# A change to a kernel

A Trainium2 kernel in raw Bass. Each change is traced through the code before it is run; then its result is given, and at the end why.

## The inputs

From the reference program:

~~~python
kernel_name = 'mk_early_fusion_d1_tok_img512_r4_ea23ac'
~~~

The reference program's inputs, by name, type and shape:

~~~text
x: float32 [32, 3, 224, 224]
txt: float32 [32, 77, 128]
L0_tok_w: float32 [128, 768]
L0_tok_b: float32 [128]
L0_attn_w_qkv: float32 [384, 128]
L0_attn_b_qkv: float32 [384]
L0_attn_w_pre: float32 [8, 8]
L0_attn_w_post: float32 [8, 8]
L0_attn_w_out: float32 [128, 128]
L0_attn_b_out: float32 [128]
L0_ffn_Wg: float32 [128, 8]
L0_ffn_W1: float32 [8, 128, 512]
L0_ffn_b1: float32 [8, 512]
L0_ffn_W2: float32 [8, 512, 128]
L0_ffn_b2: float32 [8, 128]
L0_ffn_ln_g: float32 [128]
L0_ffn_ln_b: float32 [128]
L0_ffn_out_g: float32 [128]
L0_ffn_out_b: float32 [128]
~~~

## The kernel

This version passes the check below. Parts that the changes do not touch are left out, as marked.

~~~python
import numpy as np
import concourse.bass as bass
from concourse import mybir
from contextlib import ExitStack
B, C, IMG, P16 = 32, 3, 224, 16
HP = IMG // P16
TXT, D, NH, DH = 77, 128, 8, 16
NE, FH = 8, 512
NPATCH = HP * HP
N = NPATCH + TXT
R = NPATCH // 2
NT = 3
NV = N + N % 2
NP = NT * R
FULL = N // 128
RT = N - FULL * 128
NR = 2
HR = NH // NR
RM = HR * RT
MQ = FULL * 128
NU = NH + 1
# ... lines 22 to 25 left out
FC = FH // 128
EPS = 1e-5
ROW = D + 2 * NE
TT = 256
TH = TT // 128
REGION = B * N + TT
TILES = (2 * B * N + NE * (TT - 1)) // TT
TILES += -TILES % 4
DUMMY = NE * REGION
EB = 4
UP = 4
# ... lines 37 to 58 left out
def early_fusion_kernel(nc, x, txt, w_tok, w_qkvr, small_in, w1, b2, w2, rope, tail, tiota,
# ... lines 60 to 64 left out
    with ctx:
        def sb(name, shape, dt=f32):
            return ctx.enter_context(nc.sbuf_tensor(name, shape, dt))
# ... lines 68 to 70 left out
        part, at = {}, 0
        for name, (rows_, shape) in SMALL.items():
            size = int(np.prod(shape))
            part[name] = small[0:rows_, at:at + size]
# ... lines 75 to 77 left out
            at += size
        (bqk, bv, wpre, wpostc, wpost, wout, bout, btok, wgate, lng, lnb, outg, outb, idn, b1c, iot, cst, trf, own,
         fold) = (part[name] for name in SMALL)
        wtok = sb("wtok", [KP, QP, D])
# ... lines 82 to 88 stand in the diff
        w2s = sb("w2s", [128, NE * FC * D])
        b2hl = sb("b2hl", [128, NE * D], f32r)
        cosT = sb("cosT", [D, 2, NP])
# ... lines 92 to 101 left out
        stage = sb("stage", [128, 2, 2048])
# ... lines 103 to 112 left out
        xnT = sb("xnT", [D, NP])
        xnR = sb("xnR", [D, HR, RT])
# ... lines 115 to 129 stand in the diff
        nmax = sb("nmax", [128, NU, 2])
        esum = sb("esum", [128, NU, 2])
        rsum = sb("rsum", [128, NU, 2])
        E = sb("E", [128, EB, 2, NW])
        ER = sb("ER", [RM, 2, NW])
        EK = sb("EK", [128, NR, 2, HR, RT])
        EO = sb("EO", [RM, 2, NR, HR, RT])
        AT = sb("AT", [128, NH, FULL, N])
        ATR = sb("ATR", [RM, NR, N])
        bvs = sb("bvs", [D, 2])
        oT = sb("oT", [D, NP])
# ... lines 141 to 170 left out
        cnt = sb("cnt", [1, NE])
        cni = sb("cni", [1, 2, NE], i32)
# ... lines 173 to 185 stand in the diff
        du = sb("du", [128, UP, TH, 1], u32)
        OT = arena[:, UP * TH * ROW:UP * TH * (ROW + D)].rearrange("p (u h d) -> p u h d", u=UP, h=TH)
        w = NT * D
        def parts(buf, count, size, at=0):
            flat = buf[:, at:at + count * size]
            return [flat[:, i * size:(i + 1) * size].rearrange("p (t d) -> p t d", t=NT) for i in range(count)]
        res = parts(stage[0:R].rearrange("p a n -> p (a n)"), UP, 2 * w)
        RES = [a.rearrange("p t (k d) -> p t k d", k=2) for a in res]
# ... lines 194 to 199 left out
        PS = ctx.enter_context(nc.psum_tensor("PS", [128, 8, 512], f32))
        TB, ACC, MA, MB = 4, 5, 6, 7
        acc = PS[:, ACC, 0:N]
# ... lines 203 to 209 stand in the diff
            out1 out2 out3 in0 in1 in2 in3 nr3 y3 t3 rstd3 rstd3_steps carried residual3 c3 g3 fin st0 st1 st2 st3"""
        S = {n: sem(n) for n in names.split()}
        block = ctx.enter_context(nc.Block())
        def below(b, n):
            return isinstance(b, int) and b < n
# ... lines 215 to 218 left out
        def behind(i, u, lag, has):
            if u < lag:
                return (i - 1, u - lag + NU) if has["res"] else None
            return (i, u - lag) if has["attn"] else None
        def ahead_of(i, u, lead, has):
            if u + lead < NU:
                return (i, u + lead) if has["attn"] else None
            return (i + 1, u + lead - NU) if has["emb"] else None
# ... lines 227 to 238 left out
        def slots(eng, total, stages, by_expert=()):
            ahead = [a for a, _ in stages]
            def expert(t):
                return eng.value_load(tab[0:1, 0, bass.ds(t, 1)], min_val=0, max_val=NE - 1)
            def peeled(s):
                for a, stage_ in stages:
                    if 0 <= s + a < total:
                        stage_(s + a, (s + a) % UP, *([expert(s + a)] if stage_ in by_expert else []))
            for s in range(-max(ahead), 2 * UP):
                peeled(s)
            halves = []
            for h in range(2):
                need = {u + a for a, stage_ in stages if stage_ in by_expert for u in (2 * h, 2 * h + 1)}
                if need:
                    first, count = min(need), max(need) - min(need) + 1
                    regs = [eng.alloc_register(f"expert{h}{n}") for n in range(count)]
                    halves.append((first, regs, {first + n: bass.RuntimeValue.of_register_unchecked(
                        r, min_val=0, max_val=NE - 1) for n, r in enumerate(regs)}))
            def load_experts(h, s):
                if halves:
                    first, regs, _ = halves[h]
                    eng.reg_load(regs, tab[0:1, 0, bass.ds(s + first, len(regs))])
            load_experts(0, 2 * UP)
            with eng.Fori(2 * UP, total - 2 * UP + 1, UP) as s:
                for u in range(UP):
                    if u == 0:
                        load_experts(1, s)
                    if u == 2:
                        load_experts(0, s + UP)
                    for a, stage_ in stages:
                        stage_(s + (u + a), (u + a) % UP,
                               *([halves[u // 2][2][u + a]] if stage_ in by_expert else []))
            for s in range(total - UP, total - min(ahead)):
                peeled(s)
        @block.sync
        def _(sp):
# ... lines 275 to 292 left out
            def step(i, par, has):
                if has["load"]:
                    load(i + 2, par)
                if has["res"]:
                    sp.wait_ge(S["h1"], i)
# ... lines 298 to 303 left out
            _, ends = nc.values_load_multi_w_load_instructions(basu[0:1, :], engines=[sp.engine], min_val=0,
                                                               max_val=DUMMY - TT)
# ... lines 306 to 312 left out
            def load_tile(t, u):
                row = sp.value_load(tab[0:1, 1, bass.ds(t, 1)], min_val=0, max_val=DUMMY)
                if not below(t, UP):
                    sp.wait_ge(S["xT_ps"], t - UP + 1)
                    sp.wait_ge(S["cols"], t - UP + 1)
# ... lines 318 to 320 left out
            for u in range(UP):
                sp.wait_ge(S[f"out{u}"], 16 * TH * (TILES // UP))
            sp.wait_ge(S["kept_h"], 16 * B)
            def load_image(k, p):
                if not below(k, UP):
                    sp.wait_ge(S["fin"], k - UP + 1)
                rows = results[bass.ds(k * N, N), :]
                sp.dma_start(res[p][:, 0:2], rows[0:NPATCH, :].rearrange("(t p) w -> p t w", t=2)
                             ).then_inc(S[f"in{p}"], 16)
                sp.dma_start(res[p][0:TXT, 2], rows[NPATCH:N, :]).then_inc(S[f"in{p}"], 16)
                sp.dma_start(H3[p], h1_dram[k].rearrange("p (t d) -> p t d", t=NT)).then_inc(S[f"in{p}"], 16)
            def store(k, p):
# ... lines 333 to 335 left out
                sp.dma_start(out[k, NPATCH:N, :], fin[p][0:TXT, 2, :]).then_inc(S[f"st{p}"], 16)
# ... lines 337 to 340 left out
        def _(pool):
# ... lines 342 to 360 left out
            g_.tensor_scalar(wpre[:], wpre[:], DH ** -0.5, None, ALU.mult).then_inc(S["setup_gpsimd"], 1)
            def carry_wait(c):
                return g_.tensor_tensor(holdp[:, c:c + 1], epsT[:, 0:1], epsT[:, 0:1], ALU.add)
            def norm1(b):
                pool.wait_ge(S["stats1"], b + 1)
                g_.tensor_tensor(rs1[:], mv1[:, :, 1], epsT[:], ALU.add).then_inc(S["rstd1_steps"], 1)
                pool.wait_ge(S["rstd1_steps"], b + 1)
                g_.tensor_tensor(rs1[:], rs1[:], mhalf[:], ALU.pow).then_inc(S["rstd1"], 1)
            def hb(b, par):
# ... lines 370 to 372 left out
                if not below(b, 2):
                    pool.wait_ge(S["h1"], b - 1)
                g_.tensor_tensor(HB[:, par], H0[:], bout[:].unsqueeze(1).broadcast_to([R, NT, D]),
                                 ALU.add).then_inc(S["hb"], 1)
            def rope_add(b, par, n):
# ... lines 378 to 397 stand in the diff
                pool.wait_ge(S["recip"], NU * i + u + 1)
                r, h = (u - 1) // HR, (u - 1) % HR
                if h == 0 and not below(i, 1):
                    pool.wait_ge(S["probsT_ps"], rest_no(i - 1, r) + 1)
                g_.tensor_tensor(EK[:, r, :, h], E[:, (u - 1) % EB, :, MQ:N],
                                 rsum[:, u].unsqueeze(2).broadcast_to([128, 2, RT]), ALU.mult).then_inc(S["rest"], 1)
            def norm2(b):
# ... lines 405 to 408 left out
                g_.tensor_tensor(tv2[:, 0], mv2[:, :, 1], epsT[:], ALU.add).then_inc(st, 1)
# ... lines 410 to 413 left out
                g_.tensor_tensor(tv2[:, 1], mv2[:, :, 1], nr2[:, 0], ALU.mult).then_inc(st, 1)
                pool.wait_ge(st, 6 * b + 3)
                g_.tensor_tensor(nr2[:, 1], nm2[:], mone[:], ALU.mult).then_inc(S["rstd2"], 1)
                g_.tensor_tensor(tv2[:, 2], tv2[:, 1], nr2[:, 0], ALU.mult).then_inc(st, 1)
                pool.wait_ge(st, 6 * b + 4)
                g_.tensor_tensor(tv2[:, 0], tv2[:, 2], epsT[:], ALU.add).then_inc(st, 1)
                pool.wait_ge(st, 6 * b + 5)
                g_.tensor_tensor(rr2[:], tv2[:, 0], mhalf[:], ALU.pow).then_inc(st, 1)
            def shares(j):
                st = S["share_steps"]
                pool.wait_ge(S["gap_exp"], j + 1)
                g_.tensor_tensor(ed1[:], ed[:], one3[:], ALU.add).then_inc(st, 1)
# ... lines 426 to 428 left out
                g_.tensor_tensor(cf[:, 1, :], ed[:], cf[:, 0, :], ALU.mult).then_inc(st, 1)
            def both_masks(j):
                st = S["share_steps"]
                pool.wait_ge(S["masks"], j + 1)
                g_.tensor_tensor(msb[:], mk[:, 0], mk[:, 1], ALU.add).then_inc(S["both"], 1)
                g_.tensor_tensor(ms[:], mk[:, 0], mk[:, 1], ALU.add).then_inc(st, 1)
# ... lines 435 to 438 left out
                g_.tensor_tensor(dd[:], ms[:], tokb[:], ALU.mult).then_inc(st, 1)
            def routed_columns(j, par):
# ... lines 441 to 444 left out
                g_.tensor_scalar(tokb[:], tokb[:], 2.0 * N, None, ALU.add).then_inc(S["routed_cols"], 1)
            def scatter(j, par, k):
                if k == 0:
                    pool.wait_ge(S["slots"], j + 1)
                    pool.wait_ge(S["xhat"], j + 1)
                    carry_wait(par)
                for t in range(NT):
                    rows = R if t < 2 else TXT
                    g_.indirect_dma_start(
                        out=routed, out_offset=bass.IndirectOffsetOnAxis(ap=slu[0:rows, par, k, t:t + 1], axis=0),
                        in_=xr[0:rows, par, t, :], in_offset=None).then_inc(S[f"scat{par}"], 16)
# ... lines 456 to 461 left out
            def step(i, par, has):
                for u in range(NU):
# ... lines 464 to 472 stand in the diff
                    if u == 5 and has["res"]:
                        norm2(i - 1)
                    if u == 6:
                        if has["emb"]:
                            rope_add(i + 1, 1 - par, 0)
                            rest_queries(i + 1, 1 - par)
                        if has["rout"]:
                            shares(i - 2)
                    if u == 7:
                        if has["emb"]:
                            rope_add(i + 1, 1 - par, 1)
# ... lines 484 to 489 stand in the diff
            scatter(B - 1, 1, 0)
            scatter(B - 1, 1, 1)
            def scatter_out(t, u):
# ... lines 493 to 497 left out
                for h in range(TH):
                    g_.indirect_dma_start(
                        out=results.rearrange("n (k d) -> (n k) d", k=2),
                        out_offset=bass.IndirectOffsetOnAxis(ap=du[:, u, h, :], axis=0), in_=OT[:, u, h, :],
                        in_offset=None, bounds_check=2 * B * N - 1, oob_is_err=False).then_inc(S[f"out{u}"], 16)
# ... lines 503 to 507 left out
            def norm3(k, p):
# ... lines 509 to 511 left out
                g_.tensor_tensor(rs3[:, p], mv3[:, p, :, 1], epsT[:], ALU.add).then_inc(st, 1)
# ... lines 513 to 515 left out
                g_.tensor_tensor(nm3[:, p], nm3[:, p], rs3[:, p], ALU.mult).then_inc(S["rstd3"], 1)
            slots(pool, B, [(0, norm3), (0, residual3)])
        @block.scalar
        def _(act):
# ... lines 520 to 522 left out
            for a in range(2):
                act.dma_start(stage[:, a, :], w1[:, a * 2048:(a + 1) * 2048]).then_inc(S["w1_loaded"], 16)
            for dst, src in ((w2s, w2), (tio, tiota), (tailt, tail)):
                act.dma_start(dst[:], src).then_inc(S["w2_loaded"], 16)
            def q_hi(i, par, g):
                act.wait_ge(S["qk_sb"], 2 * i + 1)
                if below(i, 1) and g == 0:
                    act.wait_ge(S["setup_gpsimd"], 5)
                if g >= QR:
# ... lines 532 to 544 stand in the diff
                    if below(i, 1):
                        act.wait_ge(S["setup_gpsimd"], 4)
                    else:
                        act.wait_ge(S["probsT_ps"], turn_no(i - 1, 0) + 1)
                        act.wait_ge(S["own"], i)
                elif u > EB or not below(i, 1):
                    old = (i, u - EB) if u > EB else (i - 1, u - EB + NH)
                    act.wait_ge(S["probsT_ps"], turn_no(*old) + 1)
                    act.wait_ge(S["rest"], NH * old[0] + old[1])
                for t in range(2):
                    rows, bank = (RM, ER[:, t, 0:N]) if u == 0 else (128, E[:, (u - 1) % EB, t, 0:N])
                    nc.scalar.activation(bank, PS[0:rows, 2 * ((par + u) % 2) + t, 0:N], ACT.Exp,
                                         bias=nmax[0:rows, u, t:t + 1], accum_out=esum[0:rows, u, t:t + 1]
                                         ).then_inc(S["exp"], 1)
            def scaled(i, u):
                act.wait_ge(S["recip"], NU * i + u + 1)
                if u == 0:
                    for t in range(2):
                        last = nc.scalar.activation(ER[:, t, 0:N], ER[:, t, 0:N], ACT.Copy,
                                                    scale=rsum[0:RM, 0, t:t + 1])
# ... lines 565 to 567 left out
                last.then_inc(S["probs_act"], 1)
            def probsT(i, u):
                act.wait_ge(S["probsT_ps"], turn_no(i, u) + 1)
                if u == 0:
                    if not below(i, 1):
                        act.wait_ge(S["av_ps"], NH * i)
                    nc.scalar.copy(AT[:, :, :, MQ:N].rearrange("p g c q -> p c g q"),
                                   PS[:, TB, 0:FULL * NH * RT].rearrange("p (c g q) -> p c g q", c=FULL, g=NH)
                                   ).then_inc(S["probsT_sb"], 1)
                else:
                    if not below(i, 1):
                        act.wait_ge(S["av_ps"], NH * (i - 1) + u)
                    nc.scalar.copy(AT[:, u - 1, :, 0:MQ], PS[:, TB, :].rearrange("p (c q) -> p c q", c=FULL)
                                   ).then_inc(S["probsT_sb"], 1)
            def restT(i, r):
                act.wait_ge(S["probsT_ps"], rest_no(i, r) + 1)
                if not below(i, 1):
                    act.wait_ge(S["av_rest"], NR * (i - 1) + r + 1)
                nc.scalar.copy(ATR[:, r, :], PS[0:RM, TB, 0:N]).then_inc(S["probsT_sb"], 1)
            def attn_out(i):
                act.wait_ge(S["av_rest"], NR * (i + 1))
                if below(i, 1):
                    act.wait_ge(S["setup_gpsimd"], 4)
                else:
                    act.wait_ge(S["proj_ps"], i)
                nc.scalar.copy(oT[:, 0:N], acc).then_inc(S["attn_sb"], 1)
            def normedT(b):
# ... lines 595 to 597 left out
                nc.scalar.copy(xnR[:], PS[:, MA, MQ:N].unsqueeze(1).broadcast_to([D, HR, RT]))
                nc.scalar.copy(xnT[:], PS[:, MA, 0:NP]).then_inc(S["xnT_sb"], 1)
            def x2_T(j):
                act.wait_ge(S["x2T_ps"], j + 1)
                if not below(j, 1):
# ... lines 603 to 613 stand in the diff
                    act.wait_ge(S["xhat"], j)
                for t in range(NT):
                    last = nc.scalar.activation(y2[:, t, :], H1[:, t, :], ACT.Identity, bias=nr2[:, 1, t:t + 1],
                                                scale=nr2[:, 0, t:t + 1])
                last.then_inc(S["y2"], 1)
            def xhat(j, par):
                act.wait_ge(S["y2"], j + 1)
                act.wait_ge(S["rstd2_steps"], 6 * j + 6)
                if not below(j, 2):
                    act.wait_ge(S[f"scat{par}"], 48 * (j - par))
                for t in range(NT):
# ... lines 625 to 640 stand in the diff
                        scaled(*before)
# ... lines 642 to 647 stand in the diff
                        restT(head[0], head[1] // HR - 1)
                    if u == 0 and has["rout"]:
# ... lines 650 to 667 stand in the diff
                if not below(t, 2):
                    act.wait_ge(S["hidden_ps"], 2 * (t - 1))
                nc.scalar.copy(xhi[:, u % 2], PS[:, u % 2, 0:TT]).then_inc(S["x_hi"], 1)
            def gelu(t, u, e):
                if not below(t, 2):
                    act.wait_ge(S["out_ps"], t - 1)
                for c in range(FC):
                    if c % 2 == 0:
                        act.wait_ge(S["hidden_ps"], 2 * t + c // 2 + 1)
                    at = (c % 2) * TT
                    last = nc.scalar.activation(GT[:, u % 2, c], PS[:, 2 + 2 * (u % 2) + c // 2, at:at + TT],
                                                ACT.Gelu_apprx_tanh, bias=b1f[:, bass.ds(e * FC + c, 1)])
# ... lines 680 to 682 left out
            def normed3(k, p):
# ... lines 684 to 687 left out
                for t in range(NT):
                    last = nc.scalar.activation(Y3[p][:, t], H3[p][:, t], ACT.Identity, bias=nr3[:, p, 1, t:t + 1],
                                                scale=nr3[:, p, 0, t:t + 1])
                last.then_inc(S["y3"], 1)
            def scale3(k, p):
                act.wait_ge(S["rstd3"], k + 1)
                for t in range(NT):
                    last = nc.scalar.activation(T3[p][:, t], T3[p][:, t], ACT.Identity, bias=nm3[:, p, t:t + 1],
                                                scale=rs3[:, p, t:t + 1])
# ... lines 697 to 699 left out
        def _(dve):
# ... lines 701 to 709 left out
            v.tensor_tensor(bias2[1][:], bias[:], bias2[0][:].bitcast(f32), ALU.subtract).then_inc(S["bias_lo"], 1)
            dve.wait_ge(S["small_weights"], 16)
            v.tensor_copy(trb[:], trf[:])
            v.tensor_reduce(bvs[:, 0:1], wpostc[:], AX.X, ALU.add).then_inc(S["bv_sum"], 1)
            dve.wait_ge(S["bv_sum"], 1)
            v.tensor_tensor(bvs[:, 1:2], bvs[:, 0:1], bv[:], ALU.mult).then_inc(S["bv_cols"], 1)
# ... lines 716 to 725 left out
            def token_stats(b):
# ... lines 727 to 731 left out
                v.tensor_tensor(H0[:, 0:2, :], PS[0:R, MA, 0:2 * D].rearrange("p (t d) -> p t d", t=2),
                                btok[:].unsqueeze(1).broadcast_to([R, 2, D]), ALU.add).then_inc(S["h0"], 1)
# ... lines 734 to 744 left out
            def rope_mul(b, n):
                for m, (dst, bank) in enumerate(((rc, MA), (rsn, MB))):
                    dve.wait_ge(S["qk_ps"], 4 * b + 2 * n + m + 1)
                    if m == 0 and not below(b, 1):
                        dve.wait_ge(S["qk_sb"], 2 * b - 1 + n)
                    v.scalar_tensor_tensor(dst[:, n, :], PS[:, bank, 0:NP], bqk[:, 2 * n + m:2 * n + m + 1],
                                           cosT[:, m, :], ALU.add, ALU.mult).then_inc(S["rope"], 1)
            def values(b, par, half):
                dve.wait_ge(S["v_ps"], b + 1)
                h0, h1 = half * HR, (half + 1) * HR
                if not below(b, 2):
                    dve.wait_ge(S["av_ps"], NH * (b - 1))
                    dve.wait_ge(S["av_rest"], NR * (b - 1))
                v.tensor_tensor(VP[:, par, h0:h1],
                                PS[:, MA, 0:MQ].rearrange("p (c d) -> p c d", c=FULL).unsqueeze(1).broadcast_to(
                                    [128, HR, FULL, D]),
                                wpost[:, h0:h1, :].unsqueeze(2).broadcast_to([128, HR, FULL, D]), ALU.mult
                                ).then_inc(S["vp"], 1)
# ... lines 763 to 780 stand in the diff
                v.reciprocal(rsum[0:rows, u], esum[0:rows, u]).then_inc(S["recip"], 1)
            def head_probs(i, u):
                dve.wait_ge(S["recip"], NU * i + u + 1)
                tile = E[:, (u - 1) % EB, 0, 0:MQ]
                v.tensor_scalar(tile, tile, rsum[:, u, 0:1], None, ALU.mult).then_inc(S["probs"], 1)
            def own_keys(i, par):
                dve.wait_ge(S["probs_act"], NU * i + 1)
                if not below(i, 2):
                    dve.wait_ge(S["probsT_ps"], rest_no(i - 2, NR - 1) + 1)
                for r in range(NR):
                    last = v.tensor_tensor(EO[:, par, r], ER[:, r, MQ:N].unsqueeze(1).broadcast_to([RM, HR, RT]),
                                           own[:], ALU.mult)
                last.then_inc(S["own"], 1)
            def head_max(i, par, u):
                dve.wait_ge(S["scores_ps"], NU * i + u + 1)
                rows, b0 = RM if u == 0 else 128, 2 * ((par + u) % 2)
                v.tensor_reduce(nmax[0:rows, u], PS[0:rows, b0:b0 + 2, 0:N], AX.X, ALU.max, negate=True
                                ).then_inc(S["max"], 1)
            def residual(j, par):
                dve.wait_ge(S["proj_ps"], j + 1)
# ... lines 801 to 804 left out
                v.tensor_tensor(H1[:], PS[0:R, MB, 0:NT * D].rearrange("p (t d) -> p t d", t=NT), HB[:, par],
                                ALU.add).then_inc(S["h1"], 1)
                dve.wait_ge(S["h1"], j + 1)
# ... lines 808 to 815 left out
            def top(j):
# ... lines 817 to 822 left out
                v.tensor_tensor(dl[:], m8[:, :, 1], m8[:, :, 0], ALU.subtract).then_inc(S["logit_gap"], 1)
# ... lines 824 to 826 left out
            def experts(j):
# ... lines 828 to 836 left out
                v.tensor_tensor(mk[:], eq[:], cst[:, 0:2], ALU.mult).then_inc(S["masks"], 1)
            def places(j, par):
# ... lines 839 to 841 left out
                v.tensor_tensor(ps_[:], PS[0:R, MB, 0:NT * NE].rearrange("p (t e) -> p t e", t=NT),
                                base[:].unsqueeze(1).broadcast_to([R, NT, NE]), ALU.add).then_inc(st, 1)
                dve.wait_ge(st, 3 * j + 1)
                for k in range(2):
                    v.tensor_tensor(sl[:, k], mk[:, k], ps_[:], ALU.mult)
                v.tensor_tensor(base[:], PS[0:R, MB, NT * NE:(NT + 1) * NE], base[:], ALU.add
                                ).then_inc(S["pos_read"], 1)
                dve.wait_ge(S["pos_read"], j + 1)
                v.tensor_reduce(slf[:], sl[:], AX.X, ALU.add).then_inc(st, 1)
# ... lines 851 to 853 left out
                v.tensor_copy(hold[:, 2:3], slf[:, 0, 0:1]).then_inc(S["slots"], 1)
            token_stats(0)
            normed(0)
            rope_mul(0, 0)
# ... lines 858 to 865 stand in the diff
                dve.wait_ge(S["w1_loaded"], 32)
                v.tensor_scalar(w1hi[:, a * 2048:(a + 1) * 2048], stage[:, a, :], lng[:, 0:1], None, ALU.mult
                                ).then_inc(S["w1_hi"], 1)
                dve.wait_ge(S["w1_hi"], a + 1)
# ... lines 870 to 876 stand in the diff
                    if before:
                        row_sums(*before)
                    if before and before[1] > 0:
                        head_probs(*before)
                    if has["attn"]:
                        head_max(i, par, u)
# ... lines 883 to 894 stand in the diff
                    if u == 2 and has["attn"]:
                        own_keys(i, par)
                    if u in (3, 5) and below(i, 1):
                        first_weights(u // 4)
                    if has["emb"]:
# ... lines 900 to 903 left out
                    if u == 5 and has["res"]:
                        residual(i - 1, 1 - par)
                    if has["rout"]:
# ... lines 907 to 912 left out
                        if u == 6:
                            experts(i - 2)
# ... lines 915 to 922 stand in the diff
                done[0] += 1
                ins.then_inc(ts, 1)
# ... lines 925 to 928 left out
            then(v.tensor_tensor(cnt[:], base[0:1, :], region, ALU.subtract))
            then(v.tensor_scalar(cni[:, 0], cnt[:], TT - 1.0, None, ALU.add))
# ... lines 931 to 940 left out
            then(v.tensor_tensor(cmp_[:], tio[:, 0].unsqueeze(2).broadcast_to([1, TILES, NE]),
                                 cum[:].unsqueeze(1).broadcast_to([1, TILES, NE]), ALU.is_ge))
            then(v.tensor_tensor(cda[:, :, 0:L], cmp_[:, :, 0:L],
                                 adr[:, 0, 0:L].unsqueeze(1).broadcast_to([1, TILES, L]), ALU.mult))
            then(v.tensor_reduce(tabf[:, 0], cmp_[:, :, 0:L], AX.X, ALU.add))
            then(v.tensor_reduce(tabf[:, 1], cda[:, :, 0:L], AX.X, ALU.add))
            then(v.tensor_tensor(tabf[:, 1], tabf[:, 1], tio[:, 1], ALU.add))
            then(v.tensor_scalar(tabf[:, 2], tabf[:, 1], -1.0, float(DUMMY), ALU.mult, ALU.add))
            then(v.tensor_tensor(tabf[:, 3], tabf[:, 2], cmp_[:, :, L], ALU.mult))
            then(v.tensor_tensor(tabf[:, 1], tabf[:, 1], tabf[:, 3], ALU.add))
# ... lines 951 to 956 stand in the diff
                    dve.wait_ge(S[f"out{u}"], 16 * TH // UP * (t - u))
                v.tensor_copy(hold[:, 3:4], mhalf[:, 0:1])
                v.tensor_copy(cd[:, u].unsqueeze(3),
                              XB[:, u, :, D:ROW].rearrange("p h (k e) -> p h k e", k=2)[:, :, :, bass.ds(e, 1)]
                              ).then_inc(S["cols"], 1)
                dve.wait_ge(S["cols"], t + 1)
                v.tensor_copy(du[:, u], cd[:, u, :, 1:2]).then_inc(S["place"], 1)
            def weights(t, u, e):
# ... lines 965 to 970 stand in the diff
                                ).then_inc(S["x_lo"], 1)
            def result(t, u):
# ... lines 973 to 979 stand in the diff
                v.tensor_copy(nr3[:, p], kept[:, bass.ds(k, 1)].rearrange("p a n t -> p (a n) t")
                              ).then_inc(S["nr3"], 1)
            def sum3(k, p):
                dve.wait_ge(S[f"in{p}"], 12 * (k - p) + 48)
                v.tensor_tensor(T3[p], RES[p][:, :, 0, :], RES[p][:, :, 1, :], ALU.add).then_inc(S["t3"], 1)
            def sum3y(k, p):
                dve.wait_ge(S["y3"], k + 1)
                dve.wait_ge(S["t3"], 2 * k + 1)
                v.tensor_tensor(T3[p], T3[p], Y3[p], ALU.add).then_inc(S["t3"], 1)
# ... lines 989 to 995 left out
            def output(k, p):
# ... lines 997 to 1000 left out
                v.tensor_tensor(fin[p], T3[p], H3[p], ALU.add).then_inc(S["fin"], 1)
            slots(dve, B, [(3, stats_back), (0, sum3), (-2, scale3), (0, sum3y), (-2, output), (0, stats3)])
        @block.tensor
        def _(pe):
            mm, tr = nc.tensor.matmul, nc.tensor.transpose
            def tok(b, p, t):
                if t == 0:
# ... lines 1008 to 1010 left out
                    else:
                        pe.wait_ge(S["vp"], 2 * b)
# ... lines 1013 to 1024 left out
            def qk(b, n, m):
# ... lines 1026 to 1031 left out
                elif not below(b, 2):
                    pe.wait_ge(S["h1"], b - 1)
                w_ = (2 * n + m) * D
                mm(PS[:, (MA, MB)[m], 0:NP], wqkv[:, w_:w_ + D], xnT[:], start=True, stop=True
                   ).then_inc(S["qk_ps"], 1)
            def vproj(b):
                pe.wait_ge(S["rope"], 4 * b + 3)
                keys = [xnT[:, t * 128:(t + 1) * 128] for t in range(FULL)] + [xnR[:].rearrange("p a n -> p (a n)")]
                for t, rows in enumerate([128] * FULL + [RM]):
                    last = mm(PS[0:rows, MA, t * D:(t + 1) * D], keys[t], wqkv[:, 4 * D:5 * D], start=True, stop=True)
# ... lines 1042 to 1061 stand in the diff
                if not (below(i, 1) and u == 0):
                    pe.wait_ge(S["probsT_sb"], n)
                pe.wait_ge(S["probs_act"], NU * i + u + 1)
                if u > 0:
                    pe.wait_ge(S["probs"], NH * i + u)
                for t in range(2):
                    for c in range(FULL):
                        keys = slice(c * 128, (c + 1) * 128)
                        if u == 0:
                            at = (c * 2 + t) * RM
                            last = tr(PS[:, TB, at:at + RM], ER[:, t, keys], idn[0:RM, 0:RM])
                        else:
                            at = (c * 2 + t) * 128
                            last = tr(PS[:, TB, at:at + 128], E[:, (u - 1) % EB, t, keys], idn[:])
                last.then_inc(S["probsT_ps"], 1)
            def rest_T(i, par, r):
                pe.wait_ge(S["probsT_sb"], rest_no(i, r))
                pe.wait_ge(S["own"], i + 1)
                pe.wait_ge(S["rest"], NH * i + (r + 1) * HR)
                for t in range(2):
                    tr(PS[0:RM, TB, t * 128:(t + 1) * 128], EK[:, r, t].rearrange("p g n -> p (g n)"), idn[:])
                mm(PS[0:RM, TB, MQ:N], EO[:, par, r].rearrange("p g n -> p (g n)"), fold[:], start=True, stop=True
                   ).then_inc(S["probsT_ps"], 1)
            def weighted(i, par, g):
                pe.wait_ge(S["probsT_sb"], turn_no(i, g + 1) + 1)
                if g == 0:
                    pe.wait_ge(S["vp"], 2 * (i + 1))
                    if not below(i, 1):
                        pe.wait_ge(S["attn_sb"], i)
                for c in range(FULL):
                    last = mm(acc, VP[:, par, g, c, :], AT[:, g, c, :], start=(g == 0 and c == 0), stop=False)
                last.then_inc(S["av_ps"], 1)
            def weighted_rest(i, par, r):
                pe.wait_ge(S["probsT_sb"], rest_no(i, r) + 1)
                pe.wait_ge(S["vp_rest"], i + 1)
                mm(acc, VR[:, par, r, :], ATR[:, r, :], start=False, stop=(r == NR - 1)).then_inc(S["av_rest"], 1)
            def proj(j):
                pe.wait_ge(S["attn_sb"], j + 1)
# ... lines 1100 to 1103 left out
                last.then_inc(S["proj_ps"], 1)
            def x2T_(j, par):
                pe.wait_ge(S["xhat"], j + 1)
                if not below(j, 1):
                    pe.wait_ge(S["pos_read"], j)
                else:
                    pe.wait_ge(S["rope"], 4 * (j + 3))
                for t in range(NT):
                    last = tr(PS[:, MB, t * R:(t + 1) * R], xr[:, par, t, 0:D], idn[0:R, 0:R])
                last.then_inc(S["x2T_ps"], 1)
# ... lines 1114 to 1119 left out
            def rank(j, emb):
# ... lines 1121 to 1123 left out
                elif below(j, B - 1):
                    pe.wait_ge(S["h1"], j + 2)
# ... lines 1126 to 1145 left out
            mm(PS[0:R, MB, 0:D], bvs[:, 1:2].broadcast_to([D, R]), wout[:], start=True, stop=True
               ).then_inc(S["bv_ps"], 1)
            def shifted_bias():
                pe.wait_ge(S["exp"], 2 * NU * B)
                pe.wait_ge(S["w1_loaded"], 32)
                w1_ = stage[:].rearrange("p a n -> p (a n)")
                for n in range(NE * FC):
                    last = mm(PS[:, 0, n:n + 1], w1_[:, n * 128:(n + 1) * 128], lnb[:, 0:1], start=True, stop=True)
                last.then_inc(S["b1_ps"], 1)
# ... lines 1155 to 1162 stand in the diff
                    lpar = par if u >= 4 else 1 - par
                    if u == 3 and last:
                        weighted(last[0], lpar, last[1] - 1)
                        weighted_rest(last[0], lpar, last[1] // HR - 1)
                    if has["attn"]:
                        scores(i, par, u)
                    if head:
                        probs_T(*head)
                    if u != 3 and last and last[1] > 0:
                        weighted(last[0], lpar, last[1] - 1)
                    if u != 3 and last and last[1] == HR:
# ... lines 1174 to 1181 stand in the diff
                        if u in (1, 2):
                            tok(i + 1, 1 - par, u - 1)
                        if u == 5:
                            xn_T(i + 1)
# ... lines 1186 to 1191 stand in the diff
                        rank(i - 2, emb)
# ... lines 1193 to 1198 stand in the diff
            pe.wait_ge(S["w2_loaded"], 48)
            pe.wait_ge(S["weights_rounded"], 2)
# ... lines 1201 to 1207 left out
            def hidden(t, u):
# ... lines 1209 to 1211 left out
                for c in range(FC):
                    if c % 2 == 0 and not below(t, 2):
                        pe.wait_ge(S["gelu"], 2 * (t - 2) + c // 2 + 1)
                    cols, at = slice(c * 128, (c + 1) * 128), (c % 2) * TT
# ... lines 1216 to 1233 left out
def kernel(x, txt, L0_tok_w, L0_tok_b, L0_attn_w_qkv, L0_attn_b_qkv, L0_attn_w_pre, L0_attn_w_post, L0_attn_w_out,
# ... lines 1235 to 1267 left out
    def rows(vec, count=R):
# ... lines 1269 to 1308 left out
~~~

## The check

Each version is built for the chip and then run in the instruction-level simulator with its race detector on. The run must end, and the outputs must be finite and agree with the reference within bounds. A version can fail by a data race, a semaphore race, a deadlock, NaN or inf, wrong values, a read of memory that it has not written, or a refusal by the build. The simulator fills memory that was never written with NaN and refuses most reads of bytes that still belong to an earlier tile. The race detector takes semaphore waits and drains, with what follows from them, as order. Queue order serves between TensorE's matmuls and transposes, except in the row-tile case below; on another engine it does not order a compute instruction's write after an earlier compute instruction's read, whatever the distance. It also counts as data races, when nothing orders them, two engines on one PSUM bank and 32-partition quadrant, reads included; two matmuls from different row tiles of one tiling mode into one bank and quadrant; and two Pool instructions in which different Q7 cores both read or both write the same 16 partitions, the cores being counted from each operand's start partition. A wait on an engine's compute instruction covers its earlier compute instructions. Most reads of SBUF or PSUM bytes last written under another tensor's name are refused, padding included.

## Change 1, to the kernel above

~~~diff
--- before.py
+++ after.py
@@ -82,7 +82,7 @@
         wqkv = sb("wqkv", [D, 5 * D])
         w1hl = sb("w1hl", [D, 2, NE * FH], f32r)
         w1hi, w1lo = w1hl[:, 0], w1hl[:, 1]
-        rounded_ = sb("rounded", [D, 4 * NP + 8 * MQ + 2 * NH * RT], f32r)
+        rounded_ = sb("rounded", [D, 4 * FH + 4 * TT], f32r)
         W1 = rounded_[:, 0:4 * FH].rearrange("p (u a n) -> p u a n", u=2, a=2)
         xhi, xlo = (rounded_[:, 4 * FH + 2 * i * TT:4 * FH + 2 * (i + 1) * TT].rearrange("p (u n) -> p u n", u=2)
                     for i in range(2))
@@ -115,15 +115,9 @@
         rc = sb("rc", [D, 2, NP])
         rsn = sb("rsn", [D, 2, NP])
         qT = sb("qT", [D, 2, NP])
-        kT = sb("kT", [D, NP])
+        kT = sb("kT", [D, 2, NP])
         QR = 4
-        at = 0
-        khi, klo = (rounded_[:, i * 2 * NP:(i + 1) * 2 * NP].rearrange("p (u n) -> p u n", u=2) for i in range(2))
-        at = 4 * NP
-        qhi, qlo = (rounded_[:, at + i * QR * MQ:at + (i + 1) * QR * MQ].rearrange("p (u n) -> p u n", u=QR)
-                    for i in range(2))
-        at += 2 * QR * MQ
-        qrh, qrl = (rounded_[:, at + i * NH * RT:at + (i + 1) * NH * RT] for i in range(2))
+        qs = sb("qs", [D, QR, MQ])
         qrf = sb("qrf", [D, NH, RT])
         VP = sb("VP", [128, 2, NH, FULL, D])
         VR = sb("VR", [RM, 2, NR, D])
@@ -173,13 +167,15 @@
         ntl = sb("ntl", [1, NE])
         cum = sb("cum", [1, NE])
         adr = sb("adr", [1, 3, NE])
-        cmp_, cda = (stage[0:1, i, 0:TILES * NE].rearrange("p (n e) -> p n e", e=NE) for i in range(2))
+        cmp_, cda = (AT[0:1, 2 * i:2 * i + 2].rearrange("p h c n -> p (h c n)")[:, 0:TILES * NE].rearrange(
+            "p (n e) -> p n e", e=NE) for i in range(2))
         tio = sb("tio", [1, 2, TILES])
         tabf = sb("tabf", [1, 4, TILES])
         tab = sb("tab", [1, 2, TILES], u32)
         basu = sb("basu", [1, NE], u32)
         tailt = sb("tailt", [128, ROW])
         XB = arena[:, 0:UP * TH * ROW].rearrange("p (u h c) -> p u h c", u=UP, h=TH)
+        warm = sb("warm", [128, 1])
         b1f = sb("b1f", [128, NE * FC])
         GT = VP[:, 0].rearrange("p (a h) t d -> p a (h t d)", a=2).rearrange("p a (c n) -> p a c n", c=FC)
         cd = sb("cd", [128, UP, TH, 2])
@@ -203,7 +199,7 @@
         names = """tok_weights qkv_weights small_weights w1_loaded w2_loaded setup_gpsimd setup_vector vp_rest w1_hi bv_sum bv_cols bv_ps bout_sb
             weights_rounded b1_ps b1_kept b2_zero bias_in bias_hi bias_lo bias_kept bias_loaded x0 x1 txt_loaded kept_h rest av_rest
             tok_ps xnT_ps qk_ps v_ps h0 bn1 bn2 bn3 stats1 stats2 stats3 rstd1 rstd1_steps xn xnT_sb hb rope qk_sb
-            k_hi k_lo q_hi q_lo qr qr_hi qr_lo vp scores_ps max exp recip probs probs_act own probsT_ps probsT_sb av_ps attn_sb proj_ps h1
+            q_scaled qr vp scores_ps max exp recip probs probs_act own probsT_ps probsT_sb av_ps attn_sb proj_ps h1
             rstd2 rstd2_steps y2 xhat x2T_ps x2T_sb gate_ps gate_sb top8 logit_gap gap_exp choice_steps masks both
             share_steps routed_cols rank_ps pos_steps pos_read slots scat0 scat1 table_steps table_ready ends_ready
             tails row0 row1 row2 row3 xT_ps w_sb x_hi x_lo hidden_ps gelu out_ps out_sb cols place out0
@@ -378,20 +374,18 @@
                 pool.wait_ge(S["rope"], 4 * b + 2 * n + 2)
                 if n == 0:
                     if not below(b, 2):
-                        pool.wait_ge(S["q_lo"], NH * (b - 1))
+                        pool.wait_ge(S["q_scaled"], NH * (b - 1))
                         pool.wait_ge(S["qr"], b - 1)
                     dst = qT[:, par]
                 else:
-                    if not below(b, 1):
-                        pool.wait_ge(S["k_hi"], b)
-                        pool.wait_ge(S["k_lo"], b)
-                    dst = kT[:]
+                    if not below(b, 2):
+                        pool.wait_ge(S["scores_ps"], NU * (b - 1))
+                    dst = kT[:, par]
                 g_.tensor_tensor(dst, rc[:, n, :], rsn[:, n, :], ALU.add).then_inc(S["qk_sb"], 1)
             def rest_queries(b, par):
                 pool.wait_ge(S["qk_sb"], 2 * b + 1)
                 if not below(b, 1):
-                    pool.wait_ge(S["qr_hi"], b)
-                    pool.wait_ge(S["qr_lo"], b)
+                    pool.wait_ge(S["scores_ps"], NU * (b - 1) + 1)
                 g_.tensor_tensor(qrf[:], qT[:, par, MQ:N].unsqueeze(1).broadcast_to([D, NH, RT]),
                                  wpre[:].unsqueeze(2).broadcast_to([D, NH, RT]), ALU.mult).then_inc(S["qr"], 1)
             def rest_keys(i, u):
@@ -464,9 +458,9 @@
                     before = behind(i, u, 1, has)
                     if before and before[1] > 0:
                         rest_keys(*before)
-                    if u == (0 if has["res"] else 7) and has["late"]:
+                    if u == 0 and has["late"]:
                         scatter(i - 3, 1 - par, 0)
-                    if u == (1 if has["res"] else 7) and has["late"]:
+                    if u == 1 and has["late"] and has["res"]:
                         scatter(i - 3, 1 - par, 1)
                     if u == 3 and has["emb"]:
                         norm1(i + 1)
@@ -484,6 +478,8 @@
                         if has["rout"]:
                             both_masks(i - 2)
                             routed_columns(i - 2, par)
+                    if u == 8 and has["late"] and not has["res"]:
+                        scatter(i - 3, 1 - par, 1)
                     if u == 8 and has["emb"]:
                         hb(i + 1, 1 - par)
             steps(pool, step)
@@ -532,13 +528,8 @@
                     act.wait_ge(S["scores_ps"], NU * i + g - QR + 2)
                 elif not below(i, 1):
                     act.wait_ge(S["scores_ps"], NU * (i - 1) + g + NH - QR + 2)
-                nc.scalar.activation(qhi[:, g % QR, :], qT[:, par, 0:MQ], ACT.Copy, scale=wpre[:, g:g + 1]
-                                     ).then_inc(S["q_hi"], 1)
-            def qr_hi(b):
-                act.wait_ge(S["qr"], b + 1)
-                if not below(b, 1):
-                    act.wait_ge(S["scores_ps"], NU * (b - 1) + 1)
-                nc.scalar.copy(qrh[:], qrf[:].rearrange("p g n -> p (g n)")).then_inc(S["qr_hi"], 1)
+                nc.scalar.activation(qs[:, g % QR, :], qT[:, par, 0:MQ], ACT.Copy, scale=wpre[:, g:g + 1]
+                                     ).then_inc(S["q_scaled"], 1)
             def exps(i, par, u):
                 act.wait_ge(S["max"], NU * i + u + 1)
                 if u == 0:
@@ -603,11 +594,6 @@
                     act.wait_ge(S["gate_ps"], j)
                 nc.scalar.activation(x2T[:], PS[:, MB, 0:NP], ACT.Identity, bias=lnb[:, 0:1], scale=lng[:, 0:1]
                                      ).then_inc(S["x2T_sb"], 1)
-            def k_hi(b, par):
-                act.wait_ge(S["qk_sb"], 2 * b + 2)
-                if not below(b, 2):
-                    act.wait_ge(S["scores_ps"], NU * (b - 1))
-                nc.scalar.copy(khi[:, par], kT[:]).then_inc(S["k_hi"], 1)
             def normed2(j):
                 act.wait_ge(S["rstd2"], j + 1)
                 if not below(j, 1):
@@ -625,16 +611,14 @@
                     last = nc.scalar.activation(xr[:, par, t, 0:D], y2[:, t, :], ACT.Copy, scale=rr2[:, t:t + 1])
                 last.then_inc(S["xhat"], 1)
             normedT(0)
-            k_hi(0, 0)
-            qr_hi(0)
             q_hi(0, 0, 0)
             q_hi(0, 0, 1)
             def step(i, par, has):
                 for u in range(NU):
-                    if u == 8 and has["emb"]:
-                        k_hi(i + 1, 1 - par)
                     head = behind(i, u, 3, has)
-                    if head:
+                    if u == 3 and has["res"]:
+                        attn_out(i - 1)
+                    if head and u != 3:
                         probsT(*head)
                     before = behind(i, u, 1, has)
                     if before:
@@ -642,6 +626,8 @@
                     lead = ahead_of(i, u, 3, has)
                     if lead and lead[1] > 0:
                         q_hi(lead[0], par if u + 3 < NU else 1 - par, lead[1] - 1)
+                    if head and u == 3:
+                        probsT(*head)
                     if has["attn"]:
                         exps(i, par, u)
                     if head and head[1] in (HR, NH):
@@ -650,18 +636,15 @@
                         xhat(i - 2, par)
                     if u == 1 and has["rout"]:
                         x2_T(i - 2)
-                    if u == 3 and has["res"]:
-                        attn_out(i - 1)
                     if u == 5 and has["rout"]:
                         act.wait_ge(S["logit_gap"], i - 1)
                         nc.scalar.activation(ed[:], dl[:], ACT.Exp).then_inc(S["gap_exp"], 1)
                     if u == 5 and has["emb"]:
                         normedT(i + 1)
-                    if u == 7 and has["emb"]:
-                        qr_hi(i + 1)
                     if u == 7 and has["res"]:
                         normed2(i - 1)
             steps(act, step)
+            nc.scalar.activation(warm[:], lng[:, 0:1], ACT.Gelu_apprx_tanh)
             act.wait_ge(S["b1_kept"], 1)
             def rounded(t, u):
                 act.wait_ge(S["xT_ps"], t + 1)
@@ -763,18 +746,6 @@
                 if half == 1:
                     v.tensor_tensor(VR[:, par], PS[0:RM, MA, MQ:MQ + D].unsqueeze(1).broadcast_to([RM, NR, D]),
                                     wpost[0:RM, NH:NH + NR, :], ALU.mult).then_inc(S["vp_rest"], 1)
-            def q_lo(i, par, g):
-                dve.wait_ge(S["q_hi"], NH * i + g + 1)
-                dve.wait_ge(S["qk_sb"], 2 * i + 1)
-                v.scalar_tensor_tensor(qlo[:, g % QR, :], qT[:, par, 0:MQ], wpre[:, g:g + 1],
-                                       qhi[:, g % QR, :].bitcast(f32), ALU.mult, ALU.subtract).then_inc(S["q_lo"], 1)
-            def qr_lo(b):
-                dve.wait_ge(S["qr_hi"], b + 1)
-                v.tensor_tensor(qrl[:], qrf[:].rearrange("p g n -> p (g n)"), qrh[:].bitcast(f32), ALU.subtract
-                                ).then_inc(S["qr_lo"], 1)
-            def k_lo(b, par):
-                dve.wait_ge(S["k_hi"], b + 1)
-                v.tensor_tensor(klo[:, par], kT[:], khi[:, par].bitcast(f32), ALU.subtract).then_inc(S["k_lo"], 1)
             def row_sums(i, u):
                 dve.wait_ge(S["exp"], 2 * (NU * i + u + 1))
                 rows = RM if u == 0 else 128
@@ -858,8 +829,6 @@
             rope_mul(0, 1)
             for half in range(2):
                 values(0, 0, half)
-            k_lo(0, 0)
-            qr_lo(0)
             dve.wait_ge(S["bv_ps"], 1)
             v.tensor_tensor(bout[:], PS[0:R, MB, 0:D], bout[:], ALU.add).then_inc(S["bout_sb"], 1)
             def first_weights(a):
@@ -870,7 +839,6 @@
                 v.scalar_tensor_tensor(w1lo[:, a * 2048:(a + 1) * 2048], stage[:, a, :], lng[:, 0:1],
                                        w1hi[:, a * 2048:(a + 1) * 2048].bitcast(f32), ALU.mult, ALU.subtract
                                        ).then_inc(S["weights_rounded"], 1)
-            q_lo(0, 0, 0)
             def step(i, par, has):
                 for u in range(NU):
                     before = behind(i, u, 1, has)
@@ -883,12 +851,6 @@
                     if has["emb"]:
                         if u in (6, 7):
                             rope_mul(i + 1, u - 6)
-                        if u == 8:
-                            k_lo(i + 1, 1 - par)
-                            qr_lo(i + 1)
-                    lead = ahead_of(i, u, 2, has)
-                    if lead and lead[1] > 0:
-                        q_lo(lead[0], par if u + 2 < NU else 1 - par, lead[1] - 1)
                     if u == 0 and has["attn"] and has["res"]:
                         for half in range(2):
                             values(i, par, half)
@@ -915,8 +877,6 @@
                         if u == 8:
                             places(i - 2, par)
             steps(dve, step)
-            dve.wait_ge(S["b1_ps"], 1)
-            v.tensor_tensor(b1f[:], PS[:, 0, 0:NE * FC], b1c[:], ALU.add).then_inc(S["b1_kept"], 1)
             ts = S["table_steps"]
             done = [0]
             def then(ins):
@@ -951,6 +911,8 @@
             then(v.tensor_copy(tab[:, 0], tabf[:, 0]))
             then(v.tensor_copy(tab[:, 1], tabf[:, 1]))
             v.tensor_copy(hold[0:1, 3:4], tabf[:, 0, 0:1]).then_inc(S["table_ready"], 1)
+            dve.wait_ge(S["b1_ps"], 1)
+            v.tensor_tensor(b1f[:], PS[:, 0, 0:NE * FC], b1c[:], ALU.add).then_inc(S["b1_kept"], 1)
             def columns(t, u, e):
                 dve.wait_ge(S[f"row{u}"], 4 * (t - u) + 16)
                 if not below(t, UP):
@@ -965,6 +927,11 @@
                 if not below(t, 2):
                     dve.wait_ge(S["hidden_ps"], 2 * (t - 1))
                 v.tensor_copy(W1[:, u % 2], w1hl[:, :, bass.ds(e * FH, FH)]).then_inc(S["w_sb"], 1)
+            for first in range(2):
+                weights(first, first, dve.value_load(tab[0:1, 0, first:first + 1], min_val=0, max_val=NE - 1))
+            def later_weights(t, u, e):
+                if not below(t, 2):
+                    weights(t, u, e)
             def split(t, u):
                 dve.wait_ge(S["x_hi"], t + 1)
                 v.tensor_tensor(xlo[:, u % 2], PS[:, u % 2, 0:TT], xhi[:, u % 2].bitcast(f32), ALU.subtract
@@ -973,7 +940,7 @@
                 dve.wait_ge(S["out_ps"], t + 1)
                 v.tensor_tensor(OT[:, u], PS[:, 6 + u % 2, 0:TH * D].rearrange("p (h d) -> p h d", h=TH),
                                 cd[:, u, :, 0:1].broadcast_to([128, TH, D]), ALU.mult).then_inc(S["out_sb"], 1)
-            slots(dve, TILES, [(2, split), (2, weights), (1, columns), (0, result)], (weights, columns))
+            slots(dve, TILES, [(2, split), (2, later_weights), (1, columns), (0, result)], (later_weights, columns))
             def stats_back(k, p):
                 if not below(k, UP):
                     dve.wait_ge(S["y3"], k - UP + 1)
@@ -1042,20 +1009,18 @@
                 last.then_inc(S["v_ps"], 1)
             def scores(i, par, u):
                 if u == 0:
-                    pe.wait_ge(S["qr_lo"], i + 1)
-                    pe.wait_ge(S["k_lo"], i + 1)
+                    pe.wait_ge(S["qr"], i + 1)
+                    pe.wait_ge(S["qk_sb"], 2 * i + 2)
                 else:
-                    pe.wait_ge(S["q_lo"], NH * i + u)
+                    pe.wait_ge(S["q_scaled"], NH * i + u)
                 if not (below(i, 1) and u < 2):
                     pe.wait_ge(S["exp"], 2 * (NU * i + u - 1))
                 for t in range(2):
-                    rows, cols = (RM, slice(t * RM, (t + 1) * RM)) if u == 0 else (128, slice(t * 128, (t + 1) * 128))
-                    hi, lo = (qrh[:, cols], qrl[:, cols]) if u == 0 else (qhi[:, (u - 1) % QR, cols],
-                                                                          qlo[:, (u - 1) % QR, cols])
-                    o = PS[0:rows, 2 * ((par + u) % 2) + t, 0:NV]
-                    mm(o, hi, khi[:, par, 0:NV], start=True, stop=False)
-                    mm(o, hi, klo[:, par, 0:NV], start=False, stop=False)
-                    last = mm(o, lo, khi[:, par, 0:NV], start=False, stop=True)
+                    if u == 0:
+                        rows, q = RM, qrf[:].rearrange("p g n -> p (g n)")[:, t * RM:(t + 1) * RM]
+                    else:
+                        rows, q = 128, qs[:, (u - 1) % QR, t * 128:(t + 1) * 128]
+                    last = mm(PS[0:rows, 2 * ((par + u) % 2) + t, 0:N], q, kT[:, par, 0:N], start=True, stop=True)
                 last.then_inc(S["scores_ps"], 1)
             def probs_T(i, u):
                 n = turn_no(i, u)
@@ -1155,8 +1120,6 @@
             def step(i, par, has):
                 emb = has["emb"]
                 for u in range(NU):
-                    if u == 4 and not has["attn"] and has["res"]:
-                        shifted_bias()
                     head = behind(i, u, 3, has)
                     hpar = par if u >= 3 else 1 - par
                     last = behind(i, u, 4, has)
@@ -1174,8 +1137,6 @@
                         weighted_rest(last[0], lpar, last[1] // HR - 1)
                     if head and head[1] in (HR, NH):
                         rest_T(head[0], hpar, head[1] // HR - 1)
-                    if u == 1 and has["rout"]:
-                        x2T_(i - 2, par)
                     if u == 2 and has["rout"]:
                         gate(i - 2)
                     if emb:
@@ -1186,6 +1147,8 @@
                         if u in (6, 7):
                             qk(i + 1, u - 6, 0)
                             qk(i + 1, u - 6, 1)
+                    if u == 1 and has["rout"]:
+                        x2T_(i - 2, par)
                     if u == 4 and has["res"]:
                         proj(i - 1)
                     if u == 8 and has["rout"]:
@@ -1193,6 +1156,7 @@
                     if u == 8 and emb:
                         vproj(i + 1)
             steps(pe, step)
+            shifted_bias()
             pe.wait_ge(S["table_ready"], 1)
             pe.wait_ge(S["attn_sb"], B)
             pe.wait_ge(S["bias_loaded"], 16)
~~~

### Trace

1. Hunks, in order.
- `rounded_` shrinks to `4 * FH + 4 * TT`. `khi/klo/qhi/qlo/qrh/qrl` go, `qs` arrives, and `kT` gains two halves.
- `cmp_`, `cda` move from `stage` to `AT`. `warm` is added. Semaphores `k_hi … qr_lo` become `q_scaled`.
- Pool: new waits in `rope_add` and `rest_queries`. The `scatter` turns move for steps without `res`.
- ACT: `q_hi` writes `qs`, and `k_hi`, `qr_hi` go. `attn_out` moves ahead at u=3, `probsT` moves after `q_hi` there, and a Gelu on `warm` follows the steps.
- DVE: `q_lo`, `qr_lo`, `k_lo` go. The `b1f` read of PSUM bank 0 moves from before the table to after `table_ready`. The first two `weights` are issued before `slots`.
- PE: `scores` is one fp32 matmul per half. `shifted_bias` moves after all steps, and `x2T_` moves after the `emb` work.

2. Shapes. N = 196 + 77 = 273, RT = 17, RM = 68, MQ = 256. `rounded_` needs 2048 words for W1 and 1024 for `xhi`, `xlo`, which is 3072 and equals `4*512 + 4*256`. It held 3496 words before. `qs` adds 1024 words and `kT` adds 294, so net growth is about 3.5 KiB per partition. The total cannot be formed from the printed lines.

3. Does `scores` read written bytes? `rope_add` writes all 294 columns of `kT[:, par]`, and `scores` reads 0:273. `qs[:, g % 4]` is written 256 wide and read in two halves of 128. `qrf` has 136 columns, read as two of 68. Output is 273 fp32, under the 512 of a bank. Both operands are fp32, and readers take 0:N. This closes on shapes.

4. Are the new reuses ordered?
- `kT[:, par]` for image b waits `scores_ps >= NU*(b-1)`, all nine scores of image b-2, its last reader.
- `qrf` for b waits `NU*(b-1)+1`, the u=0 scores of image b-1.
- `qs` slot g=4 of image i waits `NU*i + 2`, the scores at u=1 that read slot 0. For g=0 of image 1 the wait is 0+0+8-4+2 = 6, scores up to u=5, which read g=4 in slot 0.
- `qT` reuse waits `q_scaled >= NH*(b-1)` and `qr >= b-1`, both its readers for image b-2.
- `scores` waits `qr`, `qk_sb >= 2*i+2` and `q_scaled >= NH*i+u`.
All close.

5. Can the ACT order at u=3 deadlock? `attn_out(i-1)` needs `av_rest = NR*i`. PE at u=3 issues `weighted` and `weighted_rest` before `scores`. They need `restT(i-1, 1)`, which ACT issued at u=2, when head = (i-1, 8). `q_hi(i, 5)` was moved before `probsT`; that g=5 call waits `NU*i+3`, the u=2 scores, already issued on PE. No cycle. At u=1, `x2T_` needs `xhat(i-2)`, issued by ACT at u=0, so the move past `tok` makes no cycle in the printed waits.

6. Pool `scatter` without `res`: k=0 at u=0 and k=1 at u=8. `xhat(j)` needs the scatters of image j-2, which belong to an earlier step. The reused wait and parity are unchanged, so this closes.

7. `cmp_` and `cda` in `AT`. TILES = 19512 // 256 = 76, so 608 elements each. Two heads of `AT` hold 2·2·273 = 1092, and the slices 0:2 and 2:4 are disjoint. Is PE still reading `AT`? DVE's `residual(B-1)` waits `proj_ps >= B`. That follows `attn_sb`, which follows `av_rest = NR*B`, which follows every `weighted`. Closed.

8. `stage` is now read by `shifted_bias` late, and it is no longer overwritten by the table. Its next writers are the `load_image` DMAs, after SP's waits on all `out{u}`, long after `b1_ps`. Closed.

9. `shifted_bias` writes `PS[:, 0, 0:32]`. It waits `exp >= 2*NU*B`, and each exp follows its `max`, so bank 0's score readers are done.

10. Who reads those 32 columns, and when is bank 0 written again? Reader on DVE: `v.tensor_tensor(b1f[:], PS[:, 0, 0:NE * FC], b1c[:], ALU.add)`, now placed after the instruction with `.then_inc(S["table_ready"], 1)`. Next bank 0 use: ACT's `rounded(0, 0)` waits `xT_ps >= 1` and reads `PS[:, u % 2, 0:TT]`, so PE's transposes of tile 0 write bank 0, columns 0:256, before that. What holds those transposes behind the `b1f` read?
Printed PE waits after `shifted_bias`: `table_ready >= 1`, `attn_sb >= B`, `bias_loaded >= 16`, `w2_loaded >= 48`, `weights_rounded >= 2`.
Before the change `b1f` preceded `table_ready` on DVE, and a wait on an engine's compute instruction covers its earlier compute instructions, so `table_ready` covered the read. Now the read is later than that increment. Neither `attn_sb` nor `weights_rounded` can cover it, since both increments were made earlier.

11. Do other paths order it? ACT waits `b1_kept` before `rounded`, but `rounded(0)` comes after PE's transpose of tile 0, so that does not hold the transpose behind the read. The row load by SP depends on the table; in the printed `load_tile`, tiles below UP wait for no later DVE work. The body of PE's transpose stage (1201 to 1207) and SP's 306 to 312 are left out. No printed line makes them wait on `b1_kept`, and such a wait would have been redundant in the old order. The first tile has no predecessor, so reuse waits of the kind `not below(t, 2)` would not apply to it.
The two accesses are PE writing and DVE reading the same bank, all quadrants, at overlapping columns. The Trainium skill's PSUM page says a PE write and a VectorE access to one bank and quadrant must be kept apart by a semaphore, the hardware not arbitrating.

12. Remaining places. `weights(0)` and `weights(1)` read `w1hl`, written by DVE in image 0. Later DVE waits on its own `h1` cover those writes. `value_load` of `tab` follows the chained `then` steps; whether each one waits is in omitted lines 925 to 928. W1 slots 0 and 1 have no earlier readers now. `warm` is written only by ACT and its input `lng` is loaded at setup. `b1_ps` needs only PE's finished steps, so DVE's wait there makes no cycle.

13. Weighing. The attention rewrite, the `AT` alias and the reorders close. What stays open is bank 0: the `b1f` read moved past the signal that used to release PE into that bank. In the printed code nothing orders it with the first transpose. The race detector goes by order and not by timing, so the DMA delay before tile 0 arrives is no defence. The forecast is a data race on PSUM bank 0, with reservation for the unseen transpose and loader lines.

Verdict before the run: it fails with a data race (chance of passing: 30 in 100).

### Result

The version failed with a data race.

~~~text
PsumBankConflict: PSUM bank conflict (core 0): PE WRITE(PS) and the earlier DVE READ(PS) both use PSUM bank 0, partitions 0-31, and nothing orders them: the earlier instruction is DVE instruction #2411 and engine PE is only synchronized with DVE instructions through #2410.
Prior Instruction I-5605 : DVE TensorTensor wait:S[b1_ps]>=1 out=[dt.float32@b1f_set:[[32, 128], [1, 32]]] in=[dt.float32@PS_set:[[4096, 128], [1, 32]], dt.float32@small_set+2079:[[2496, 128], [1, 32]]] op=AluOpType.add  update:S[b1_kept]++1
Current Instruction I-8542 :  PE Matmult wait:S[row0]>=16 out=[dt.float32@PS_set:[[4096, 128], [1, 128]]] in=[dt.float32@small_set+1951:[[2496, 128], [1, 128]], dt.float32@arena_set:[[3136, 128], [1, 128]]] start_tensor_calc=True stop_tensor_calc=True is_transpose=True tile_size=(128, 128) tile_position=(0, 0) 
~~~

## Trying a fix

Step 10 found it. DVE instruction #2411 (I-5605) is the `b1f` add reading PSUM bank 0; PE is synchronized only through #2410. I-8542 is the transpose waiting on `row0`. PE needs a wait on `b1_kept`, which also covers the earlier `table_ready`.

~~~diff
--- before.py
+++ after.py
@@ -1158,5 +1158,5 @@
             steps(pe, step)
             shifted_bias()
-            pe.wait_ge(S["table_ready"], 1)
+            pe.wait_ge(S["b1_kept"], 1)
             pe.wait_ge(S["attn_sb"], B)
             pe.wait_ge(S["bias_loaded"], 16)
~~~

The wait on `b1_kept` puts every later PE write into bank 0 behind the `b1f` read. No cycle arises: DVE needs `b1_ps`, which PE raises in `shifted_bias` before this wait, and the table needs only finished PE work. `b1_kept` follows `table_ready` on DVE, so nothing covered before is lost. The remaining risk is a later fault hidden by this one, in the early `weights` calls or left-out lines. Chance of passing: 87 in 100.

The patched version passed the check.

The run confirms that a wait on `b1_kept` gives the missing order; the patched version was not run on a chip. It is a cure: the increment belongs to the `b1f` read itself. It gives up any overlap of that read with the PE work after the wait. Just before the first transpose of tile 0 would also serve, but those lines are left out. No run tested the change's other hunks alone.

## Why change 1 failed

The deciding rule is in the check: two engines on one PSUM bank and 32-partition quadrant need an order, and a wait on an engine's compute instruction covers that instruction and its earlier compute instructions, not later ones. In the first kernel the `b1f` line stood before the table code, so `table_ready` covered it.

The skill's PSUM page says hardware does not arbitrate: overlap in time raises `PSUM_COLLISION` and can corrupt the read. By the code, a read later than the transpose would take transposed data as bias. Whether the DMA delay before the transpose hides this on a chip is not known from these runs.

The trace in hindsight. Step 10 decided it, and the message confirms the gap it named.

Step 11 rested on the omitted transpose and loader lines. Its remark that a wait "would have been redundant" in the old order is right, since `table_ready` covered the read there, but it does not prove that no such wait stood in those lines. The message settles that doubt: the transpose carries a wait on `row0`, and no order after the read.

Step 2's unformed total and step 12's `tab` reads, which relied on omitted lines, are settled for the check by the patched version's pass. The trace named no second fault, and the run showed none.

To carry over. When a PSUM access moves later on its engine, past a semaphore increment that another engine waits on, find that engine's next access to the same bank and 32-partition quadrant, reads included, and check that its waits still put it after the moved access. A wait by a third engine does not serve unless the engine of that next access in turn waits for something the third engine does after its wait.
